# A change to a kernel

A Trainium2 kernel in raw Bass. Each change is traced through the code before it is run; then its result is given, and at the end why.

## The inputs

From the reference program:

~~~python
kernel_name = 'mk_xattn_ffn_d2_seqx_r8_fd53e4'
~~~

The reference program's inputs, by name, type and shape:

~~~text
x: float32 [4, 256, 256]
ctx_1024: float32 [4, 256, 128]
fside_BxSx2_0: float32 [4, 256, 2]
L0_xattn_in_proj_w: float32 [256, 128]
L0_xattn_conv_w: float32 [256, 1, 4]
L0_xattn_conv_b: float32 [256]
L0_xattn_x_proj_w: float32 [40, 256]
L0_xattn_dt_proj_w: float32 [256, 8]
L0_xattn_dt_proj_b: float32 [256]
L0_xattn_A_log: float32 [256, 16]
L0_xattn_D: float32 [256]
L0_ffn_w_gate: float32 [8, 256]
L0_ffn_w1: float32 [8, 704, 256]
L0_ffn_w2: float32 [8, 256, 704]
L0_ffn_w3: float32 [8, 704, 256]
L1_xattn_Wq: float32 [256, 256]
L1_xattn_Wkv: float32 [128, 512]
L1_xattn_Wout: float32 [256, 256]
L1_xattn_bout: float32 [256]
L1_ffn_ln_w: float32 [256]
L1_ffn_ln_b: float32 [256]
L1_ffn_W1: float32 [1024, 256]
L1_ffn_b1: float32 [1024]
L1_ffn_W2: float32 [256, 1024]
L1_ffn_b2: float32 [256]
~~~

## The kernel

This version passes the check below. Parts that the changes do not touch are left out, as marked.

~~~python
from contextlib import ExitStack
from functools import partial
import numpy as np
import concourse.bass as bass
from concourse import mybir
P = 128
B, L, H = 4, 256, 256
T = B * L
NT = T // P
CTX = 128
DI, NST, DTR, TAPS = 256, 16, 8, 4
ND = DI // P
PADL = L + TAPS - 1
E, I = 8, 704
IC = I // 2
KI = (I + P - 1) // P
SLOT_TILES = (2 * T + E * (P - 1)) // P
NHEAD, HD = 32, 8
HPU = 4
UNITS = B * NHEAD // HPU
HS = 32
F = 4 * H
# ... lines 23 to 29 stand in the diff
I32, U32 = mybir.dt.int32, mybir.dt.uint32
ALU = mybir.AluOpType
ACT = mybir.ActivationFunctionType
AX = mybir.AxisListType
LOG1P = ((1.0093576, 1.1060659), (-0.08225361, 3.257479), (-1.4247395, 2.7021122), (-2.3216915, 0.43240824))
LOG1P_SCALE = 0.0052326242
def _columns(*sizes):
    at, out = 0, {}
# ... lines 38 to 41 left out
MIX, MIX_N = _columns(("in_proj", DI), ("x_proj", ND * (96 + DTR)), ("conv_w", ND * TAPS),
                      ("conv_b", ND), ("dt_b", ND), ("skip", ND), ("a_log", ND * NST))
CON, CON_N = _columns(("ident", P), ("lut", LUTN), ("lut_key", LUTN), ("expert_order", NT * E),
# ... lines 45 to 47 left out
ROUTE, ROUTE_N = _columns(("w_gate", 2 * E), ("pos", NT * 8), ("wkv", 2 * H))
FILLED = 3
# ... lines 50 to 58 stand in the diff
    def peeled(r):
        for s, stage in stages:
            if 0 <= r - s < count:
                stage(r - s, (r - s) % turn)
    for r in range(first):
        peeled(r)
    if loops:
        with eng.Fori(0, loops) as v:
            for j in range(turn):
                for s, stage in stages:
                    stage(v * turn + (first + j - s), (first + j - s) % turn)
    for r in range(first + turn * loops, count + late):
        peeled(r)
def unrolled(count, stages):
    for r in range(count + max(late for late, _ in stages)):
        for late, stage in stages:
            if 0 <= r - late < count:
                stage(r - late)
def build(nc, x, ctx_t, mix, dt_proj, route, w13, w2, late, ffn_w1, ffn_w2, con, con16, bc_select, ident_b, out,
# ... lines 78 to 80 left out
    with ExitStack() as ctx:
        def sb(name, shape, dt=F32):
# ... lines 83 to 85 left out
        ps = ctx.enter_context(nc.psum_tensor("ps", [P, 8, 512], F32))
        xa = sb("resid", [P, NT, H])
        zrow = sb("zeros", [P, H])
        xn = sb("normed", [P, NT, H])
        ctxt = sb("ctx_t", [P, T])
        mixp = sb("mix_params", [P, MIX_N])
        dtp = sb("dt_proj", [P, DI])
        routep = sb("route_params", [P, ROUTE_N])
        cons = sb("constants", [P, CON_N])
        cons16 = sb("constants16", [P, 3 * P], F16)
        identb = sb("ident_b", [P, P], BF16)
        w1q = sb("w1_quant_t", [P, 2, F], BF16)
        w2q = sb("w2_quant_t", [P, F // P, H], BF16)
        stats = sb("stats", [P, NT, 6])
        mv = sb("mean_var", [P, NT, 2])
        sd = sb("deviation", [P, NT])
        rs = sb("inv_deviation", [P, NT])
        gate_w = sb("gate_weights", [P, 2, NT])
        slots_i = sb("slots", [P, 2, NT], I32)
        tile_expert = sb("tile_expert", [P, SLOT_TILES + 1], I32)
        ang = sb("angles", [P, 2 * NT * 8])
        ang2 = sb("angles_reduced", [P, 2 * NT * 8])
        sin8 = sb("signed_sin", [P, NT * 8])
        rope_s = sb("rope_scratch", [P, H])
        W13E = 2 * 2 * I
        W2E = KI * H
        weights = sb("weights", [P, E * (W13E + W2E)])
        work = sb("work", [P, 8000])
        w13s = weights[:, 0:E * W13E].rearrange("p (e m k n) -> p e m k n", e=E, m=2, k=2)
        w13h = weights[:, 0:E * W13E].bitcast(F16).rearrange("p (e m k n two) -> p e m k n two", e=E, m=2, k=2, two=2)
        chunks = weights[:, 0:E * W13E].rearrange("p (i n) -> p i n", n=SPLIT)
        chunks_h = weights[:, 0:E * W13E].bitcast(F16).rearrange("p (i n two) -> p i n two", n=SPLIT, two=2)
        NSPLIT = E * W13E // SPLIT
        w2s = weights[:, E * W13E:].rearrange("p (e j n) -> p e j n", e=E, j=KI)
        class Carve:
            def __init__(self, base, at=0):
                self.base, self.at = base, at
            def __call__(self, n, dt=F32):
                words = n if dt in (F32, I32, U32) else (n + 1) // 2
                got = self.base[:, self.at:self.at + words]
                self.at += words
                assert self.at <= self.base.shape[1], (self.at, self.base.shape)
                return got if dt == F32 else got.bitcast(dt)
        def col(table, tensor, name, a=0, b=None):
            lo, hi = table[name]
            return tensor[:, lo + a:(hi if b is None else lo + b)]
        ident = col(CON, cons, "ident")
        ident16, before16, ones16 = (cons16[:, i * P:(i + 1) * P] for i in range(3))
        EARLY = 5
# ... lines 135 to 141 left out
        state = [c(T) for _ in range(4)]
        mixed_y = [c(T) for _ in range(ND)]
        acoef = c(ND * NST)
        c = Carve(work)
        crow = [c(T) for _ in range(2)]
        dtl = c(T)
        c2 = Carve(weights, EARLY * W13E + 16 * P)
        c2.at = EARLY * W13E + 16 * P + T // 2 + 3 * ND * T
# ... lines 150 to 153 left out
        sp_squares += [sp_abs, Carve(work, 4 * T)(ND * T).rearrange("p (d t) -> p d t", d=ND)]
        c3b = Carve(work, 3 * T)
# ... lines 156 to 163 stand in the diff
        zero_pad, proj_mm, proj_copied, conv_done, u_done = map(
            sem, ("zero_pad", "proj_mm", "proj_copied", "conv_done", "u_done"))
        xproj_mm, bc_top, dtl_copied, dt_mm, sp_parts, bc_split, dt_ready, a_ready = map(
            sem, ("xproj_mm", "bc_top", "dtl_copied", "dt_mm", "sp_parts", "bc_split", "dt_ready", "a_ready"))
        b_mm, c_mm, c_copied, decay_done, drive_done, scan_done, prod_done, y_mm = map(
            sem, ("b_mm", "c_mm", "c_copied", "decay_done", "drive_done", "scan_done", "prod_done", "y_mm"))
        gate_done, gated, yt_mm, mixed = map(sem, ("gate_done", "gated", "yt_mm", "mixed"))
        xnt_mm, xnt_copied, logit_mm, picked, rank_mm, slots_ready, scattered = map(
            sem, ("xnt_mm", "xnt_copied", "logit_mm", "picked", "rank_mm", "slots_ready", "scattered"))
        wt_mm, wt_copied, wquant = map(sem, ("wt_mm", "wt_copied", "wquant"))
        row_in = [sem(f"row_in{i}") for i in range(2)]
        row_out = [sem(f"row_out{i}") for i in range(2)]
        row_mm, rowt_copied, up_mm, silu_done, h_done, ht_mm, ht_copied, down_mm, down_copied = map(
# ... lines 177 to 180 left out
        stack_zero, v_copied, roped, cast_hi, stacked, q_mm, rope_tab, sin_done = map(
            sem, ("stack_zero", "v_copied", "roped", "cast_hi", "stacked", "q_mm", "rope_tab", "sin_done"))
        k_mm, v_mm, k_saved, v_saved, k_roped, rope_step, sin_signed, stack_ones = map(
            sem, ("k_mm", "v_mm", "k_saved", "v_saved", "k_roped", "rope_step", "sin_signed", "stack_ones"))
        q_raw, pq_step, stacked_late, vst_zero = map(sem, ("q_raw", "pq_step", "stacked_late", "vst_zero"))
        y_saved = sem("y_saved")
# ... lines 187 to 201 left out
        rt_lut = c(NT * LUTN)
        mask16 = c(NT * E, F16)
        small = [c(NT) for _ in range(6)]
        cum = c(4 * E)
# ... lines 206 to 234 stand in the diff
        late_end = c.at
        qst = c(UNITS * 2 * P, F16).rearrange("p (u t r) -> p u t r", u=UNITS, t=2)
        kst = c(UNITS * 2 * P, F16).rearrange("p (u t r) -> p u t r", u=UNITS, t=2)
        vst = c(UNITS * 2 * P).rearrange("p (u t r) -> p u t r", u=UNITS, t=2)
# ... lines 239 to 266 left out
        gqt = [c(F, BF16).rearrange("p (k t) -> p k t", k=F // P) for _ in range(2)]
# ... lines 268 to 280 stand in the diff
            return st.rearrange("p (b g) t (j r) -> p b g t j r", b=B, r=HS)[:, t // 2, :, t % 2]
        @block.sync
        def _(sp):
            sp.dma_start(ctxt[:], ctx_t).then_inc(in_mix, 16)
            sp.dma_start(mixp[:], mix).then_inc(in_mix, 16)
            sp.dma_start(dtp[96:96 + DTR, :], dt_proj).then_inc(in_mix, 16)
# ... lines 287 to 292 left out
            if upto >= 2:
                def load_w13(e, loaded=in_w13):
                    sp.dma_start(w13s[:, e].rearrange("p m k n -> p (m k n)"), w13[e]).then_inc(loaded, 16)
                def load_w2(e):
                    sp.dma_start(w2s[:, e].rearrange("p j n -> p (j n)"), w2[e]).then_inc(in_w2, 16)
                for e in range(EARLY):
                    load_w13(e)
                sp.wait_ge(zero_pad, 3)
# ... lines 301 to 324 stand in the diff
            if upto < 4:
                sp.wait_ge([None, mixed, combined, attn_done][upto], [None, B, NT, NT][upto])
                sp.dma_start(out.rearrange("(t p) h -> p t h", p=P), xa[:]).then_inc(out_done, 16)
                sp.wait_ge(out_done, 16)
            else:
# ... lines 330 to 333 left out
                sp.wait_ge(out_done, 16 * NT)
        @block.gpsimd
        def _(pool):
            nc.gpsimd.memset(xpad[:, :, :, 0:TAPS - 1], 0.0).then_inc(zero_pad, 1)
# ... lines 338 to 361 stand in the diff
                ins.then_inc(rope_step, 1)
                pool.wait_ge(rope_step, steps[0])
            pool.wait_ge(k_saved, NT // 2)
            pool.wait_ge(sin_signed, 1)
# ... lines 366 to 459 left out
        def _(pe):
# ... lines 461 to 484 left out
            def spread(k):
# ... lines 486 to 495 left out
                last.then_inc(c_mm, 1)
            def add_y(k):
# ... lines 498 to 516 stand in the diff
                for half in halves:
                    pe.wait_ge(ln_out, seen - (NT // 2 if half == 0 else 0))
                    for k in range(2):
                        for t in range(4):
# ... lines 521 to 527 stand in the diff
                for k in range(2):
# ... lines 529 to 534 left out
            for t in range(NT - 1):
                after = NT - 1 - t
                mm(ps[:, 1, (t + 1) * E:NT * E], ones16,
                   mask16[:, t * E:(t + 1) * E].unsqueeze(1).broadcast_to([P, after, E]),
                   start=False, stop=(t == NT - 2), skip_group_check=True)
# ... lines 540 to 571 stand in the diff
            def turn_rows(i, b):
                pe.wait_ge(row_in[b], (i // 2) * 16 + 16 if isinstance(i, int) else (i - b) * 8 + 16)
                need(pe, row_low, i)
                for k in range(2):
                    last = nc.tensor.transpose(ps[:, 6, k * P:(k + 1) * P], xg[b][:, k * P:(k + 1) * P], ident)
# ... lines 577 to 582 stand in the diff
                for m in range(2):
# ... lines 584 to 609 left out
                last.then_inc(down_mm, 1)
# ... lines 611 to 619 stand in the diff
                        last = mm(ps[:, 4 + g, (t % 2) * H:(t % 2 + 1) * H], xnt3[:, k, t * P:(t + 1) * P],
# ... lines 621 to 765 left out
        def _(act):
            A = nc.scalar.activation
            ln_tiles = [0]
            def deviation(first=0, last=NT):
                ln_tiles[0] += last - first
                act.wait_ge(ln_mv, ln_tiles[0])
                A(sd[:, first:last], mv[:, first:last, 1], ACT.Sqrt, bias=eps_t).then_inc(ln_sd, 1)
            eps_t = EPS
            deviation()
            for d in range(ND):
                act.wait_ge(proj_mm, d + 1)
                for h in range(2):
                    A(xpad[:, d, 2 * h:2 * h + 2, TAPS - 1:], ps[:, 2 * d + h, :].rearrange("p (b l) -> p b l", b=2),
                      ACT.Copy).then_inc(proj_copied, 1)
# ... lines 780 to 785 stand in the diff
            A(bcst[0:96, :], ps[0:96, 4:6, :], ACT.Copy).then_inc(bc_top, 1)
            A(acoef, col(MIX, mixp, "a_log"), ACT.Exp).then_inc(act_step, 1)
            act.wait_ge(act_step, 1)
            A(acoef, acoef, ACT.Copy, scale=-1.0).then_inc(a_ready, 1)
            for d in range(ND):
                act.wait_ge(dt_mm, d + 1)
                v = ps[:, 2 * d:2 * d + 2, :]
                bias = col(MIX, mixp, "dt_b", d, d + 1)
# ... lines 794 to 801 left out
            def decays(k):
                d, n = k // NST, k % NST
                if k == 0:
                    act.wait_ge(dt_ready, ND)
                need(act, scan_done, k - 3)
# ... lines 807 to 889 stand in the diff
                A(silu_h[b].rearrange("p (h n) -> p h n", h=2), ps[:, 0:2, 0:IC], ACT.Silu,
                  scale=1.0 / WSCALE).then_inc(silu_done, 1)
            def copy_ht(i, b):
                act.wait_ge(ht_mm, 2 * i + 1)
                need(act, down_mm, i - 1)
                A(ht[b][:, 0:3, :], ps[:, 4, 0:3 * P], ACT.Copy).then_inc(ht_copied, 1)
# ... lines 896 to 901 left out
            def cast_tile(st, src, second, t):
                dst = of_units(st, t)
                src = src.rearrange("p (g j r) -> p g j r", g=8, r=HD)
                A(dst[:, :, :, 0:8], src, ACT.Copy).then_inc(cast_hi, 1)
                A(dst[:, :, :, second:second + 8], src, ACT.Copy).then_inc(cast_hi, 1)
            act.wait_ge(down_mm, SLOT_TILES)
            A(vst.rearrange("p u t r -> p (u t) r"), ident.unsqueeze(1).broadcast_to([P, 2 * UNITS, P]), ACT.Copy,
              scale=0.0).then_inc(vst_zero, 1)
            act.wait_ge(stack_ones, 1)
# ... lines 911 to 928 stand in the diff
                act.wait_ge(roped, t + 1)
# ... lines 930 to 939 left out
            def exps(n, b, heads):
                need(act, pv_mm, n - 1)
                for j in heads:
                    act.wait_ge(s_mm, HPU * n + (j + 1))
                    A(pexp[b % 2][:, 2 * j * L:2 * (j + 1) * L], ps[:, 4 + j % 2, :], ACT.Exp,
                      scale=float(1.0 / np.sqrt(HD))).then_inc(exp_done, 1)
# ... lines 946 to 989 left out
        def _(dve):
            v = nc.vector
            chain = [0]
            def link(ins):
                chain[0] += 1
                ins.then_inc(ln_chain, 1)
                dve.wait_ge(ln_chain, chain[0])
            sums, rounds, outs = [0], [0], [0]
            def ln_sums(src, t):
                sums[0] += 1
                v.bn_stats(stats[:, t, :], src[:, t, :]).then_inc(ln_stats, 1)
            def ln_moments(tiles=range(NT)):
                rounds[0] += 1
# ... lines 1003 to 1014 stand in the diff
                                    ALU.mult).then_inc(ln_out, 1)
                if sums_too:
                    for i, t in enumerate(tiles):
                        dve.wait_ge(ln_out, outs[0] - len(tiles) + i + 1)
                        ln_sums(dst, t)
# ... lines 1020 to 1073 left out
            def save_y(d):
                dve.wait_ge(y_mm, (d + 1) * NST)
                v.scalar_tensor_tensor(out=mixed_y[d], in0=u[:, d, :], scalar=col(MIX, mixp, "skip", d, d + 1),
                                       in1=ps[:, 6:8, :].rearrange("p a n -> p (a n)"), op0=ALU.mult, op1=ALU.add) \
                    .then_inc(y_saved, 1)
            def first_y(k):
# ... lines 1080 to 1112 stand in the diff
                link(v.tensor_scalar(am, am, 2.0 ** -100, None, ALU.max))
                link(v.tensor_scalar(e2.bitcast(I32), am.bitcast(I32), 0x7F800000, None, ALU.bitwise_and))
                link(v.tensor_scalar(inv.bitcast(I32), e2.bitcast(I32), -1.0, float(0x7F000000 + (6 << 23)),
                                     ALU.mult, ALU.add))
                link(v.tensor_scalar(sc, e2, 1.0 / 64, None, ALU.mult))
            def mx_quant(dst, src, y, scr, nb):
                def blocks(a):
                    return a.rearrange("p (n k) -> p n k", k=BLK)
                mx_scales(scr, blocks(src))
                _, _, inv, sc = scr
                link(v.tensor_tensor(blocks(y), blocks(src), inv.unsqueeze(2).broadcast_to([P, nb, BLK]), ALU.mult))
                link(v.tensor_scalar(y, y, MAGIC, -MAGIC, ALU.add, ALU.add))
# ... lines 1125 to 1136 stand in the diff
                return a.rearrange("p (t e) -> p t e", t=NT)
            def over(a):
                return a.unsqueeze(2).broadcast_to([P, NT, E])
            m_, k2_, ev, den, rec_, _ = small
# ... lines 1141 to 1151 left out
            link(v.tensor_tensor(v3(oh2), v3(key2), over(m_), ALU.is_equal))
# ... lines 1153 to 1167 stand in the diff
            link(v.tensor_scalar(tiles, tiles, MAGIC, -MAGIC, ALU.add, ALU.add))
            link(v.tensor_tensor_scan(upto_, col(CON, cons, "ones"), tiles, 0.0, ALU.mult, ALU.add))
            link(v.tensor_tensor(before, upto_, tiles, ALU.subtract))
            link(v.scalar_tensor_tensor(out=v3(pe_), in0=before.unsqueeze(1).broadcast_to([P, NT, E]),
                                        scalar=float(P), in1=v3(ps[:, 1, 0:NT * E]), op0=ALU.mult, op1=ALU.add))
# ... lines 1173 to 1187 stand in the diff
            link(v.tensor_scalar(ang2[:], ang2[:], -MAGIC, None, ALU.add))
# ... lines 1189 to 1194 stand in the diff
                need(dve, ht_mm, 2 * i - 2)
# ... lines 1196 to 1198 left out
            def rest_of_rows(i, b):
# ... lines 1200 to 1214 stand in the diff
                v.memset(kst.rearrange("p u t (j r) -> p (u t j) r", r=HS)[:, :, 24:25], -1.0).then_inc(stack_ones, 1)
            def low_halves(st, src, t, seen, low):
                dst = of_units(st, t)
# ... lines 1218 to 1360 left out
    lut = np.floor(np.exp(key / 128.0) * 65536)
    freq = np.array([1.0, 1.0, 0.01, 0.01] * 2, np.float32)
    before = np.triu(np.ones((P, P)), 1)
# ... lines 1364 to 1399 left out
~~~

## The check

Each version is built for the chip and then run in the instruction-level simulator with its race detector on. The run must end, and the outputs must be finite and agree with the reference within bounds. A version can fail by a data race, a semaphore race, a deadlock, NaN or inf, wrong values, a read of memory that it has not written, or a refusal by the build. The simulator fills memory that was never written with NaN and refuses most reads of bytes that still belong to an earlier tile.

## Change 1, to the kernel above

~~~diff
--- before.py
+++ after.py
@@ -23,7 +23,8 @@
 BLK = 32
 LUTN = 129
 WSCALE = 256.0
-SPLIT = 1024
+SPLIT = 704
+SCANNED = 3
 EPS = 1e-5
 MAGIC = 12582912.0
 F32, BF16, F16 = mybir.dt.float32, mybir.dt.bfloat16, mybir.dt.float16
@@ -50,9 +51,9 @@
 def need(eng, sem, value):
     if not isinstance(value, int) or value > 0:
         eng.wait_ge(sem, value)
-def skewed(eng, count, stages, turn=2):
+def skewed(eng, count, stages, turn=2, peel=0):
     late = max(s for s, _ in stages)
-    first = late + late % 2 + turn
+    first = max(late + late % 2 + turn, peel)
     loops = (count - first) // turn
     if loops < 2:
         loops = 0
@@ -156,8 +157,10 @@
         rem = c3b(T)
         in_x, in_mix, in_misc, in_con, in_late, in_ffnw, out_done, zeroed = map(
             sem, ("in_x", "in_mix", "in_misc", "in_con", "in_late", "in_ffnw", "out_done", "zeroed"))
-        in_w13, in_w13_next, in_w2, w_scaled, w_hi, w_lo_dve, w_lo_pool, w_placed, row_low = map(
-            sem, ("in_w13", "in_w13_next", "in_w2", "w_scaled", "w_hi", "w_lo_dve", "w_lo_pool", "w_placed", "row_low"))
+        in_w13, in_w13_late, in_w2, w_scaled, w_hi, w_lo, w_placed, row_low = map(
+            sem, ("in_w13", "in_w13_late", "in_w2", "w_scaled", "w_hi", "w_lo", "w_placed", "row_low"))
+        last_prod, gated_first, gates_done, sqrt_ready, silu_ready, scatter_issued = map(
+            sem, ("last_prod", "gated_first", "gates_done", "sqrt_ready", "silu_ready", "scatter_issued"))
         in_ffn2 = sem("in_ffn2")
         ln_stats, ln_mv, ln_sd, ln_out, ln_chain = map(sem, ("ln_stats", "ln_mv", "ln_sd", "ln_out", "ln_chain"))
         dve_step, act_step = sem("dve_step"), sem("act_step")
@@ -206,29 +209,30 @@
         texp = c((SLOT_TILES + 1) * E)
         xnt_at = c.at
         xnt = c(2 * T).rearrange("p (k t) -> p k t", k=2)
-        fwq = c(2 * T, BF16)
-        fw_scr = [c(64) for _ in range(4)]
         c = Carve(work, xnt_at)
         xg = [c(H) for _ in range(2)]
         xgt = [[c(2 * P, F16) for _ in range(2)] for _ in range(2)]
         silu_h = [c(I) for _ in range(2)]
         hbuf = [c(I) for _ in range(2)]
-        vraw = c(NT * H).rearrange("p (t h) -> p t h", t=NT)
+        fw_raw = c(2 * F)
+        c = Carve(dtp)
+        fw_scr = [c(64) for _ in range(4)]
         c = Carve(work)
         ht = [c(KI * P).rearrange("p (j s) -> p j s", j=KI) for _ in range(2)]
         yrow = [c(H) for _ in range(2)]
         assert c.at <= xnt_at
-        W2_LATE = 5
-        fw_raw = [weights[:, E * W13E + W2_LATE * W2E + m * 2048:E * W13E + W2_LATE * W2E + (m + 1) * 2048]
-                  for m in range(2)]
-        split_at = work.shape[1] - 5 * SPLIT // 2
-        c = Carve(work, split_at)
-        rounded = [c(SPLIT, F16) for _ in range(5)]
-        SPLIT_POOL = range(5, 16)
-        SPLIT_DVE = [i for i in range(NSPLIT) if i not in SPLIT_POOL]
-        PRE_FROM, PRE_EARLY, PRE_TO = SPLIT_POOL[0] * SPLIT, EARLY * W13E, (SPLIT_POOL[-1] + 1) * SPLIT
-        PRE = (PRE_EARLY - PRE_FROM) // NST
-        assert PRE * NST == PRE_EARLY - PRE_FROM and PRE_TO <= (EARLY + 1) * W13E
+        rounded = [Carve(work, 4 * T + 64 + b * SPLIT // 2)(SPLIT, F16) for b in range(5)]
+        rounded_late = Carve(mixp)(SPLIT, F16)
+        STEPS = ND * NST
+        PER = W13E // SPLIT
+        NSCAN = SCANNED * PER
+        assert PER * SPLIT == W13E
+        PIECES = [("scale", 0), ("round", 0)]
+        for i in range(1, NSCAN):
+            PIECES += [("scale", i), ("round", i), ("place", i - 1)]
+        PIECES.append(("place", NSCAN - 1))
+        PIECE_AT = [3 + p * 28 // len(PIECES) for p in range(len(PIECES))]
+        ROUND_AT = {i: PIECE_AT[p] for p, (what, i) in enumerate(PIECES) if what == "round"}
         c = Carve(weights)
         gat = [[c(H) for _ in range(2)] for _ in range(4)]
         late_s = c(LATE_N)
@@ -268,13 +272,13 @@
         fs = [[c(F // BLK) for _ in range(4)] for _ in range(2)]
         f2 = [c(H, BF16) for _ in range(2)]
         r4 = [c(H, BF16) for _ in range(2)]
-        STEPS = ND * NST
         def driven(k):
             return ps[:, 2 * (k % 2):2 * (k % 2) + 2, :]
         bank16 = [ps[:, b, :].bitcast(F16) for b in range(8)]
         bankb = [ps[:, b, :].bitcast(BF16) for b in range(8)]
         block = ctx.enter_context(nc.Block())
         QN = 2
+        QUANT_FROM = 9
         VB, KB = (6, 7, 0, 3), (1, 2, 4, 5)
         QD = 2
         def of_units(st, t):
@@ -301,24 +305,22 @@
                 sp.dma_start(routed.rearrange("(i p) h -> p i h", p=P),
                              zrow[:].unsqueeze(1).broadcast_to([P, SLOT_TILES, H])).then_inc(zeroed, 16)
                 sp.wait_ge(mixed, B)
-                sp.dma_start(fw_raw[0], ffn_w1).then_inc(in_ffnw, 16)
-                load_w13(EARLY, in_w13_next)
-                sp.dma_start(fw_raw[1], ffn_w2).then_inc(in_ffn2, 16)
-                for e in range(EARLY + 1, E):
-                    load_w13(e)
-                for e in range(W2_LATE):
+                for e in range(EARLY, E):
+                    load_w13(e, in_w13_late)
+                for e in range(E):
                     load_w2(e)
-                sp.wait_ge(wquant, QN)
-                for e in range(W2_LATE, E):
-                    load_w2(e)
+                sp.dma_start(fw_raw, ffn_w1).then_inc(in_ffnw, 16)
                 sp.wait_ge(scattered, 32 * NT)
                 def load_rows(i, b):
                     need(sp, row_mm, i - 1)
                     sp.dma_start(xg[b], routed[bass.ds(i * P, P), :]).then_inc(row_in[b], 16)
+                    if isinstance(i, int) and i == QUANT_FROM + 7:
+                        sp.wait_ge(wquant, 1)
+                        sp.dma_start(fw_raw, ffn_w2).then_inc(in_ffn2, 16)
                 def store_rows(i, b):
                     sp.wait_ge(down_copied, i + 1)
                     sp.dma_start(expert_out[bass.ds(i * P, P), :], yrow[b]).then_inc(row_out[b], 16)
-                skewed(sp, SLOT_TILES, [(0, load_rows), (3, store_rows)])
+                skewed(sp, SLOT_TILES, [(0, load_rows), (3, store_rows)], peel=QUANT_FROM + 8)
             if upto >= 3:
                 sp.wait_ge(down_mm, SLOT_TILES)
                 sp.dma_start(late_s, late).then_inc(in_late, 16)
@@ -338,24 +340,47 @@
             nc.gpsimd.memset(bcst, 0.0).then_inc(zero_pad, 1)
             nc.gpsimd.memset(zrow[:], 0.0).then_inc(zero_pad, 1)
             def times_c(k):
-                pool.wait_ge(c_copied, k + 1)
-                pool.wait_ge(scan_done, k + 1)
-                nc.gpsimd.tensor_tensor(state[k % 4], state[k % 4], crow[k % 2], ALU.mult).then_inc(prod_done, 1)
-            unrolled(STEPS, [(0, times_c)])
+                if k < STEPS - 1:
+                    pool.wait_ge(c_copied, k + 1)
+                    pool.wait_ge(scan_done, k + 1)
+                if k < STEPS - 1:
+                    nc.gpsimd.tensor_tensor(state[k % 4], state[k % 4], crow[k % 2], ALU.mult).then_inc(prod_done, 1)
+            def low_w(k):
+                for i in range(NSCAN):
+                    if ROUND_AT[i] == k:
+                        pool.wait_ge(w_hi, i + 1)
+                        nc.gpsimd.tensor_tensor(chunks_h[:, i, :, 1], chunks[:, i, :], rounded[i % 5], ALU.subtract) \
+                          .then_inc(w_lo, 1)
+            def gate_first(k):
+                if k == NST + 3:
+                    pool.wait_ge(y_saved, 1)
+                    pool.wait_ge(gate_done, 1)
+                    yb = mixed_y[0].rearrange("p (b l) -> p b l", b=B)
+                    nc.gpsimd.tensor_tensor(yb, yb, xn[:].rearrange("p (b e) l -> p b e l", e=ND)[:, :, 0, :],
+                                            ALU.mult).then_inc(gated_first, 1)
+            unrolled(STEPS, [(0, times_c), (0, low_w), (0, gate_first)])
             if upto < 2:
                 return
-            for i in SPLIT_POOL:
-                pool.wait_ge(w_hi, i + 1)
-                nc.gpsimd.tensor_tensor(chunks_h[:, i, :, 1], chunks[:, i, :], rounded[i % 5], ALU.subtract) \
-                  .then_inc(w_lo_pool, 1)
             pool.wait_ge(zeroed, 16)
-            pool.wait_ge(slots_ready, 1)
             pool.wait_ge(ln_out, 2 * NT)
-            for t in range(NT):
-                for s in range(2):
+            for s in range(2):
+                pool.wait_ge(slots_ready, s + 1)
+                for t in range(NT):
                     pool.indirect_dma_start(
                         routed, bass.IndirectOffsetOnAxis(ap=slots_i[:, s, t:t + 1].bitcast(U32), axis=0),
                         xn[:, t, :], None).then_inc(scattered, 16)
+            nc.gpsimd.memset(rope_s[:, 0:4], 0.0).then_inc(scatter_issued, 1)
+            pool.wait_ge(gates_done, 1)
+            pool.wait_ge(y_saved, ND)
+            for i in range(NSCAN, NSPLIT):
+                pool.wait_ge(w_scaled, NSCAN + i // PER - SCANNED + 1)
+                nc.gpsimd.tensor_copy(rounded_late, chunks[:, i, :]).then_inc(w_hi, 1)
+                pool.wait_ge(w_hi, i + 1)
+                nc.gpsimd.tensor_tensor(chunks_h[:, i, :, 1], chunks[:, i, :], rounded_late, ALU.subtract) \
+                  .then_inc(w_lo, 1)
+                pool.wait_ge(w_lo, i + 1)
+                nc.gpsimd.tensor_copy(chunks_h[:, i, :, 0], rounded_late).then_inc(w_placed, 1)
+                pool.wait_ge(w_placed, i + 1)
             steps = [0]
             def rope_link(ins):
                 steps[0] += 1
@@ -498,19 +523,31 @@
                 n = k % NST
                 if k == NST:
                     pe.wait_ge(y_saved, 1)
-                pe.wait_ge(prod_done, k + 1)
+                if k < STEPS - 1:
+                    pe.wait_ge(prod_done, k + 1)
                 for h in range(2):
+                    if k == STEPS - 1:
+                        pe.wait_ge(last_prod, h + 1)
                     last = mm(ps[:, 6 + h, :], ident, state[k % 4][:, h * 512:(h + 1) * 512],
                               start=(n == 0), stop=(n == NST - 1))
                 last.then_inc(y_mm, 1)
             unrolled(STEPS, [(0, spread), (2, add_y)])
-            pe.wait_ge(gated, ND)
+            def turn_y(b, d):
+                for h in range(2):
+                    last = nc.tensor.transpose(ps[:, b, h * H + d * P:h * H + (d + 1) * P],
+                                               mixed_y[d][:, b * L + h * P:b * L + (h + 1) * P], ident)
+                return last
+            def hold_array(count):
+                for _ in range(count):
+                    mm(ps[:, 7, :], ident16, ident16.unsqueeze(1).broadcast_to([P, 4, P]), start=True, stop=True,
+                       skip_group_check=True)
+            pe.wait_ge(scan_done, STEPS)
+            pe.wait_ge(gated_first, 1)
             for b in range(B):
-                for h in range(2):
-                    for d in range(ND):
-                        last = nc.tensor.transpose(ps[:, b, h * H + d * P:h * H + (d + 1) * P],
-                                                   mixed_y[d][:, b * L + h * P:b * L + (h + 1) * P], ident)
-                last.then_inc(yt_mm, 1)
+                turn_y(b, 0)
+            pe.wait_ge(gated, 1)
+            for b in range(B):
+                turn_y(b, 1).then_inc(yt_mm, 1)
             if upto < 2:
                 return
             def transpose_normed(dst_banks, seen, halves=(0, 1)):
@@ -521,7 +558,9 @@
                             last = nc.tensor.transpose(ps[:, dst_banks + 2 * k + half, t * P:(t + 1) * P],
                                                        xn[:, half * 4 + t, k * P:(k + 1) * P], ident)
                         last.then_inc(xnt_mm, 1)
+            hold_array(8)
             pe.wait_ge(mixed, B)
+            hold_array(8)
             transpose_normed(4, 2 * NT)
             for t in range(NT):
                 pe.wait_ge(xnt_copied, 2 + t // 4 * 2)
@@ -540,32 +579,25 @@
             for t in range(NT):
                 last = mm(ps[:, 2, 0:E], ones16, mask16[:, t * E:(t + 1) * E], start=(t == 0), stop=(t == NT - 1))
             last.then_inc(rank_mm, 1)
-            def turn_weights(m):
-                pe.wait_ge(wquant, m + 1)
-                need(pe, wt_copied, 2 * m)
+            def turn_weights(m, bank):
                 for q in range(2):
                     for t in range(8):
-                        src = fwq[:, t * H + q * P:t * H + (q + 1) * P] if m == 0 else \
-                            fwq[:, q * F + t * P:q * F + (t + 1) * P]
-                        last = nc.tensor.transpose(bankb[4 + q][:, t * P:(t + 1) * P], src, identb[:])
+                        src = w1q[:, t // 4, (t % 4) * H + q * P:(t % 4) * H + (q + 1) * P] if m == 0 else \
+                            w2q[:, q * 4 + t // 2, (t % 2) * P:(t % 2 + 1) * P]
+                        last = nc.tensor.transpose(bankb[bank + q][:, t * P:(t + 1) * P], src, identb[:])
                     last.then_inc(wt_mm, 1)
             def project_ctx(g, bank, first, done):
                 for t in range(2 * g, 2 * g + 2):
                     last = mm(ps[:, bank, (t % 2) * H:(t % 2 + 1) * H], ctxt[:, t * P:(t + 1) * P],
                               col(ROUTE, routep, "wkv", first, first + H), start=True, stop=True)
                 last.then_inc(done, 1)
-            turn_weights(0)
+            pe.wait_ge(slots_ready, 1)
             for g in range(NT // 2):
-                project_ctx(g, VB[g], H, v_mm)
-            pe.wait_ge(slots_ready, 1)
-            project_ctx(0, KB[0], 0, k_mm)
-            project_ctx(1, KB[1], 0, k_mm)
-            turn_weights(1)
-            pe.wait_ge(wt_copied, 2 * QN)
-            project_ctx(2, KB[2], 0, k_mm)
-            project_ctx(3, KB[3], 0, k_mm)
+                project_ctx(g, KB[g], 0, k_mm)
+            pe.wait_ge(scattered, 32 * NT)
+            hold_array(12)
+            pe.wait_ge(slots_ready, 3)
             pe.wait_ge(k_saved, NT // 2)
-            pe.wait_ge(w_placed, NSPLIT)
             pe.wait_ge(in_w2, 16 * E)
             def expert_of(i):
                 return pe.value_load(tile_expert[0:1, bass.ds(i, 1)], min_val=0, max_val=E - 1)
@@ -577,6 +609,7 @@
                 last.then_inc(row_mm, 1)
             def up(i, b):
                 e = expert_of(i)
+                pe.wait_ge(w_placed, e * PER + PER)
                 pe.wait_ge(row_low, i + 1)
                 need(pe, h_done, i)
                 parts = ((0, 0), (0, 1), (1, 0))
@@ -611,9 +644,17 @@
             skewed(pe, SLOT_TILES, [(2, turn_h), (0, turn_rows), (1, up), (2, down)])
             if upto < 3:
                 return
+            for g in range(NT // 2):
+                project_ctx(g, g, H, v_mm)
+            pe.wait_ge(wquant, QN)
+            pe.wait_ge(down_copied, SLOT_TILES)
+            for m in range(QN):
+                turn_weights(m, 4 + 2 * m)
             pe.wait_ge(in_late, 16)
-            pe.wait_ge(down_copied, SLOT_TILES)
+            pe.wait_ge(v_copied, NT)
             def project_q(g):
+                if g == 0:
+                    pe.wait_ge(wt_copied, 2 * QN)
                 pe.wait_ge(xnt_copied, 6 + g // 2 * 2)
                 for t in range(2 * g, 2 * g + 2):
                     for k in range(2):
@@ -780,6 +821,8 @@
             for d in range(ND):
                 act.wait_ge(conv_done, d + 1)
                 A(u[:, d, :], conv[:, d, :], ACT.Silu, bias=col(MIX, mixp, "conv_b", d, d + 1)).then_inc(u_done, 1)
+            act.wait_ge(ln_out, NT)
+            A(xn[:], xn[:], ACT.Silu).then_inc(gate_done, 1)
             act.wait_ge(xproj_mm, 1)
             A(dtl[96:96 + DTR, :], ps[96:96 + DTR, 4:6, :], ACT.Copy).then_inc(dtl_copied, 1)
             act.wait_ge(zero_pad, 2)
@@ -807,83 +850,60 @@
                 A(decay[k % 4], dts[:, d, :], ACT.Exp, scale=acoef[:, n + d * NST:n + d * NST + 1]) \
                     .then_inc(decay_done, 1)
             def copy_c(k):
+                if k == STEPS - 1:
+                    return
                 act.wait_ge(c_mm, k + 1)
                 need(act, prod_done, k - 1)
                 A(crow[k % 2], ps[:, 4:6, :], ACT.Copy).then_inc(c_copied, 1)
-            def prescale(k):
-                if k == 0:
-                    act.wait_ge(in_w13, 16 * EARLY)
-                if k % ND == 0:
-                    words = weights[:, k // ND * PRE + PRE_FROM:(k // ND + 1) * PRE + PRE_FROM]
-                    A(words, words, ACT.Copy, scale=WSCALE).then_inc(w_scaled, 1)
-            unrolled(STEPS, [(0, decays), (0, copy_c), (0, prescale)] if upto >= 2 else [(0, decays), (0, copy_c)])
-            act.wait_ge(ln_out, NT)
-            A(xn[:], xn[:], ACT.Silu).then_inc(gate_done, 1)
+            def split_w(k):
+                for (what, i), at in zip(PIECES, PIECE_AT):
+                    if at != k:
+                        continue
+                    if what == "scale":
+                        if i == 0:
+                            act.wait_ge(in_w13, 16 * EARLY)
+                        A(chunks[:, i, :], chunks[:, i, :], ACT.Copy, scale=WSCALE).then_inc(w_scaled, 1)
+                    elif what == "round":
+                        act.wait_ge(w_scaled, i + 1)
+                        need(act, w_placed, i - 4)
+                        A(rounded[i % 5], chunks[:, i, :], ACT.Copy).then_inc(w_hi, 1)
+                    else:
+                        act.wait_ge(w_lo, i + 1)
+                        A(chunks_h[:, i, :, 0], rounded[i % 5], ACT.Copy).then_inc(w_placed, 1)
+            unrolled(STEPS, [(0, decays), (0, copy_c), (0, split_w)] if upto >= 2 else [(0, decays), (0, copy_c)])
             if upto < 2:
                 return
-            def round_w(i):
-                if (i + 1) * SPLIT <= (EARLY + 1) * W13E:
-                    act.wait_ge(in_w13, 16 * EARLY)
-                else:
-                    act.wait_ge(in_w13, 16 * (E - 1))
-                need(act, w_placed, i - 4)
-                if i in SPLIT_POOL:
-                    act.wait_ge(w_scaled, NST + int((i + 1) * SPLIT > PRE_EARLY))
-                A(rounded[i % 5], chunks[:, i, :], ACT.Copy, scale=1.0 if i in SPLIT_POOL else WSCALE) \
-                    .then_inc(w_hi, 1)
-            def place_w(first, last):
-                for i in range(first, last):
-                    if i in SPLIT_DVE:
-                        act.wait_ge(w_lo_dve, SPLIT_DVE.index(i) + 1)
-                    else:
-                        act.wait_ge(w_lo_pool, SPLIT_POOL.index(i) + 1)
-                    A(chunks_h[:, i, :, 0], rounded[i % 5], ACT.Copy).then_inc(w_placed, 1)
-                    if i + 5 < NSPLIT:
-                        round_w(i + 5)
-            for i in range(5):
-                round_w(i)
-            place_w(0, 7)
+            A(sd[:, 0:1], ident[:, 0:1], ACT.Sqrt, bias=eps_t).then_inc(sqrt_ready, 1)
             def copy_normed(dst, bank, seen, steps=range(4)):
                 for i in steps:
                     half, k = i // 2, i % 2
                     act.wait_ge(xnt_mm, seen + i + 1)
                     A(dst[:, k, half * 512:(half + 1) * 512], ps[:, bank + 2 * k + half, :], ACT.Copy) \
                         .then_inc(xnt_copied, 1)
-            deviation()
+            act.wait_ge(sqrt_ready, 1)
+            for half in range(2):
+                deviation(half * NT // 2, (half + 1) * NT // 2)
             copy_normed(xnt, 4, 0)
-            place_w(7, 8)
-            act.wait_ge(in_w13_next, 16)
-            A(weights[:, PRE_EARLY:PRE_TO], weights[:, PRE_EARLY:PRE_TO], ACT.Copy, scale=WSCALE) \
-                .then_inc(w_scaled, 1)
-            place_w(8, 12)
-            for m, dst in enumerate((w1q, w2q)):
-                for q in range(2):
-                    act.wait_ge(wt_mm, 2 * m + q + 1)
-                    if m == 0:
-                        A(w1q[:, q, :], bankb[4 + q], ACT.Copy).then_inc(wt_copied, 1)
-                    else:
-                        A(w2q[:, :, q * P:(q + 1) * P], bankb[4 + q].rearrange("p (t r) -> p t r", r=P),
-                          ACT.Copy).then_inc(wt_copied, 1)
-                if m == 0:
-                    place_w(12, SPLIT_POOL[-1] + 1)
-            place_w(SPLIT_POOL[-1] + 1, NSPLIT)
-            act.wait_ge(w_placed, NSPLIT)
-            for g in range(NT // 2):
-                act.wait_ge(v_mm, g + 1)
-                A(vraw[:, 2 * g:2 * g + 2, :], ps[:, VB[g], :], ACT.Copy).then_inc(v_saved, 1)
+            for e in range(SCANNED, E):
+                if e == EARLY:
+                    act.wait_ge(in_w13_late, 16 * (E - EARLY))
+                words = weights[:, e * W13E:(e + 1) * W13E]
+                A(words, words, ACT.Copy, scale=WSCALE).then_inc(w_scaled, 1)
+            act.wait_ge(rope_tab, 1)
+            A(ang[:], ang2[:], ACT.Sin).then_inc(sin_done, 1)
+            act.wait_ge(sqrt_ready, 1)
+            A(sd[:, 0:1], ident[:, 0:1], ACT.Silu).then_inc(silu_ready, 1)
             act.wait_ge(scattered, 32 * NT)
             for g in range(NT // 2):
                 act.wait_ge(k_mm, g + 1)
                 A(xn[:, 2 * g:2 * g + 2, :], ps[:, KB[g], :], ACT.Copy).then_inc(k_saved, 1)
-            act.wait_ge(slots_ready, 1)
+            act.wait_ge(gates_done, 1)
+            act.wait_ge(slots_ready, 3)
             act.wait_ge(logit_mm, 1)
             def copy_rows(i, b):
                 act.wait_ge(row_mm, i + 1)
                 need(act, up_mm, 2 * i - 2)
                 A(xgt[b][0], ps[:, 6, 0:2 * P], ACT.Copy).then_inc(rowt_copied, 1)
-                if isinstance(i, int) and i == 0:
-                    act.wait_ge(rope_tab, 1)
-                    A(ang[:], ang2[:], ACT.Sin).then_inc(sin_done, 1)
             def silus(i, b):
                 act.wait_ge(up_mm, 2 * i + 1)
                 need(act, h_done, i - 1)
@@ -911,18 +931,31 @@
             act.wait_ge(k_roped, NT)
             for t in range(NT):
                 cast_tile(kst, xn[:, t, :], 8, t)
-            def stack_v(first, last):
-                for t in range(first, last):
-                    A(of_units(vst, t)[:, :, :, 0:HD], vraw[:, t, :].rearrange("p (g j r) -> p g j r", g=8, r=HD),
+            def stack_v(g):
+                act.wait_ge(v_mm, g + 1)
+                for t in range(2):
+                    A(of_units(vst, 2 * g + t)[:, :, :, 0:HD],
+                      ps[:, g, t * H:(t + 1) * H].rearrange("p (g j r) -> p g j r", g=8, r=HD),
                       ACT.Copy).then_inc(v_copied, 1)
+            def copy_weights():
+                for m, dst in enumerate((w1q, w2q)):
+                    act.wait_ge(wt_mm, 2 * m + 2)
+                    for q in range(2):
+                        if m == 0:
+                            A(w1q[:, q, :], bankb[4 + q], ACT.Copy).then_inc(wt_copied, 1)
+                        else:
+                            A(w2q[:, :, q * P:(q + 1) * P], bankb[6 + q].rearrange("p (t r) -> p t r", r=P),
+                              ACT.Copy).then_inc(wt_copied, 1)
             def save_q(g):
                 act.wait_ge(q_mm, g + 1)
                 A(rope_a[:, 2 * g * H:2 * (g + 1) * H], ps[:, 4 + g, :], ACT.Copy).then_inc(q_raw, 1)
             act.wait_ge(vst_zero, 1)
-            act.wait_ge(v_saved, NT // 2)
-            stack_v(0, NT)
+            for g in range(NT // 2):
+                stack_v(g)
             for half in range(2):
                 deviation(half * NT // 2, (half + 1) * NT // 2)
+                if half == 0:
+                    copy_weights()
                 copy_normed(xnt3, 0, 4, (2 * half, 2 * half + 1))
             act.wait_ge(stack_zero, 1)
             for t in range(QD):
@@ -1003,12 +1036,12 @@
                 dve.wait_ge(ln_stats, sums[0])
                 for t in tiles:
                     v.bn_aggr(mv[:, t, :], stats[:, t, :]).then_inc(ln_mv, 1)
-            def ln_scale(tiles):
-                dve.wait_ge(ln_sd, rounds[0])
+            def ln_scale(tiles, back=0):
+                dve.wait_ge(ln_sd, rounds[0] - back)
                 at = slice(tiles[0], tiles[-1] + 1)
                 link(v.reciprocal(rs[:, at], sd[:, at]))
-            def ln_apply(src, dst, tiles=range(NT), sums_too=False):
-                ln_scale(tiles)
+            def ln_apply(src, dst, tiles=range(NT), sums_too=False, back=0):
+                ln_scale(tiles, back)
                 for t in tiles:
                     outs[0] += 1
                     v.tensor_scalar(dst[:, t, :], src[:, t, :], mv[:, t, 0:1], rs[:, t:t + 1], ALU.subtract,
@@ -1080,33 +1113,34 @@
                 if k == NST + 1:
                     save_y(0)
             unrolled(STEPS, [(0, drives), (0, scans), (0, first_y)])
-            def rests(chunk_numbers):
-                for i in chunk_numbers:
-                    dve.wait_ge(w_hi, i + 1)
-                    v.scalar_tensor_tensor(out=chunks_h[:, i, :, 1], in0=chunks[:, i, :], scalar=WSCALE,
-                                           in1=rounded[i % 5], op0=ALU.mult, op1=ALU.subtract).then_inc(w_lo_dve, 1)
-            if upto >= 2:
-                rests(SPLIT_DVE[:2])
+            dve.wait_ge(c_mm, STEPS)
+            dve.wait_ge(scan_done, STEPS)
+            for h in range(2):
+                st = state[(STEPS - 1) % 4][:, h * 512:(h + 1) * 512]
+                v.tensor_tensor(st, st, ps[:, 4 + h, :], ALU.mult).then_inc(last_prod, 1)
             save_y(ND - 1)
             dve.wait_ge(gate_done, 1)
             dve.wait_ge(y_saved, ND)
-            for d in range(ND):
-                yb = mixed_y[d].rearrange("p (b l) -> p b l", b=B)
-                v.tensor_tensor(yb, yb, xn[:].rearrange("p (b e) l -> p b e l", e=ND)[:, :, d, :], ALU.mult) \
-                    .then_inc(gated, 1)
-            for b in range(B):
+            yb = mixed_y[1].rearrange("p (b l) -> p b l", b=B)
+            v.tensor_tensor(yb, yb, xn[:].rearrange("p (b e) l -> p b e l", e=ND)[:, :, 1, :], ALU.mult) \
+                .then_inc(gated, 1)
+            def add_mixed(b):
                 dve.wait_ge(yt_mm, b + 1)
                 v.tensor_tensor(xa[:, 2 * b:2 * b + 2, :].rearrange("p a h -> p (a h)"),
                                 xa[:, 2 * b:2 * b + 2, :].rearrange("p a h -> p (a h)"), ps[:, b, :], ALU.add) \
                     .then_inc(mixed, 1)
+            for half in range(2):
+                for b in range(2 * half, 2 * half + 2):
+                    add_mixed(b)
+                for b in range(2 * half, 2 * half + 2):
+                    dve.wait_ge(mixed, b + 1)
+                    for t in range(2 * b, 2 * b + 2):
+                        ln_sums(xa, t)
+                ln_moments(range(half * NT // 2, (half + 1) * NT // 2))
             if upto < 2:
                 return
-            rests(SPLIT_DVE[2:SPLIT_POOL[0]])
-            dve.wait_ge(mixed, B)
-            for t in range(NT):
-                ln_sums(xa, t)
-            ln_moments()
-            ln_apply(xa, xn)
+            for half in range(2):
+                ln_apply(xa, xn, range(half * NT // 2, (half + 1) * NT // 2), back=1 - half)
             def mx_scales(scr, amax_in):
                 am, e2, inv, sc = scr
                 link(v.tensor_reduce(am, amax_in, AX.X, ALU.max, apply_absolute_value=True))
@@ -1125,12 +1159,21 @@
                 return v.scalar_tensor_tensor(out=blocks(dst), in0=blocks(y), scalar=127.0,
                                               in1=sc.unsqueeze(2).broadcast_to([P, nb, BLK]), op0=ALU.min,
                                               op1=ALU.mult)
-            def quant_weights(m):
-                dve.wait_ge((in_ffnw, in_ffn2)[m], 16)
-                if m:
-                    dve.wait_ge(wt_mm, 2 * m)
-                mx_quant(fwq, fw_raw[m], fw_raw[m], fw_scr, 64).then_inc(wquant, 1)
-            quant_weights(0)
+            def quant_weights(m, step):
+                dst = (w1q, w2q)[m].rearrange("p a b -> p (a b)").rearrange("p (n k) -> p n k", k=BLK)
+                raw = fw_raw.rearrange("p (n k) -> p n k", k=BLK)
+                _, _, inv, sc = fw_scr
+                if step == 0:
+                    dve.wait_ge((in_ffnw, in_ffn2)[m], 16)
+                    mx_scales(fw_scr, raw)
+                elif step == 1:
+                    link(v.tensor_tensor(raw, raw, inv.unsqueeze(2).broadcast_to([P, 64, BLK]), ALU.mult))
+                elif step == 2:
+                    link(v.tensor_scalar(fw_raw, fw_raw, MAGIC, -MAGIC, ALU.add, ALU.add))
+                else:
+                    v.scalar_tensor_tensor(out=dst, in0=raw, scalar=127.0,
+                                           in1=sc.unsqueeze(2).broadcast_to([P, 64, BLK]), op0=ALU.min,
+                                           op1=ALU.mult).then_inc(wquant, 1)
             dve.wait_ge(logit_mm, 1)
             li, sh, key, key2, oh1, oh2, pe_, tmp = rt[:8]
             def v3(a):
@@ -1153,15 +1196,6 @@
             v.tensor_tensor(mask16, oh1, oh2, ALU.add).then_inc(picked, 1)
             link(v.tensor_tensor(tmp, oh2, sh, ALU.mult))
             link(v.tensor_reduce(k2_, v3(tmp), AX.X, ALU.add))
-            lt = rt_lut.rearrange("p (t n) -> p t n", t=NT)
-            link(v.tensor_tensor(lt, col(CON, cons, "lut_key").unsqueeze(1).broadcast_to([P, NT, LUTN]),
-                                 k2_.unsqueeze(2).broadcast_to([P, NT, LUTN]), ALU.is_equal))
-            link(v.tensor_tensor(lt, lt, col(CON, cons, "lut").unsqueeze(1).broadcast_to([P, NT, LUTN]), ALU.mult))
-            link(v.tensor_reduce(ev, lt, AX.X, ALU.add))
-            link(v.tensor_scalar(den, ev, 65536.0, None, ALU.add))
-            link(v.reciprocal(rec_, den))
-            link(v.tensor_scalar(gate_w[:, 0, :], rec_, 65536.0, None, ALU.mult))
-            link(v.tensor_tensor(gate_w[:, 1, :], rec_, ev, ALU.mult))
             dve.wait_ge(rank_mm, 1)
             tiles, upto_, before = cum[:, 0:E], cum[:, E:2 * E], cum[:, 2 * E:3 * E]
             link(v.tensor_scalar(tiles, ps[:, 2, 0:E], 1.0 / P, (P - 1.0) / P - 0.5 + 0.5 / P, ALU.mult, ALU.add))
@@ -1173,15 +1207,17 @@
             for s, oh in enumerate((oh1, oh2)):
                 link(v.tensor_tensor(tmp, oh, pe_, ALU.mult))
                 link(v.tensor_reduce(m_, v3(tmp), AX.X, ALU.add))
-                link(v.tensor_copy(slots_i[:, s, :], m_))
+                v.tensor_copy(slots_i[:, s, :], m_).then_inc(slots_ready, 1)
+                if s == 0:
+                    dve.wait_ge(slots_ready, 1)
             tx = texp.rearrange("p (i e) -> p i e", e=E)
             link(v.tensor_tensor(tx, col(CON, cons, "tile_index").unsqueeze(2).broadcast_to([P, SLOT_TILES + 1, E]),
                                  upto_.unsqueeze(1).broadcast_to([P, SLOT_TILES + 1, E]), ALU.is_ge))
             te = rt_lut[:, 0:SLOT_TILES + 1]
             link(v.tensor_reduce(te, tx, AX.X, ALU.add))
-            v.tensor_scalar(tile_expert[:], te, float(E - 1), None, ALU.min).then_inc(slots_ready, 1)
-            quant_weights(1)
-            rests(SPLIT_DVE[SPLIT_POOL[0]:])
+            link(v.tensor_scalar(tile_expert[:], te, float(E - 1), None, ALU.min))
+            dve.wait_ge(slots_ready, 2)
+            v.memset(m_, 0.0).then_inc(slots_ready, 1)
             link(v.tensor_tensor(ang[:, 0:64], col(ROUTE, routep, "pos"), col(CON, cons, "freq"), ALU.mult))
             link(v.tensor_scalar(ang[:, 64:128], ang[:, 0:64], float(np.pi / 2), None, ALU.add))
             link(v.tensor_scalar(ang2[:], ang[:], float(1 / (2 * np.pi)), MAGIC, ALU.mult, ALU.add))
@@ -1189,6 +1225,20 @@
             link(v.scalar_tensor_tensor(out=ang2[:], in0=ang2[:], scalar=float(-2 * np.pi), in1=ang[:], op0=ALU.mult,
                                         op1=ALU.add))
             v.tensor_scalar(ang2[:], ang2[:], 3.1415925, -3.1415925, ALU.min, ALU.max).then_inc(rope_tab, 1)
+            dve.wait_ge(scatter_issued, 1)
+            lt = rt_lut.rearrange("p (t n) -> p t n", t=NT)
+            link(v.tensor_tensor(lt, col(CON, cons, "lut_key").unsqueeze(1).broadcast_to([P, NT, LUTN]),
+                                 k2_.unsqueeze(2).broadcast_to([P, NT, LUTN]), ALU.is_equal))
+            link(v.tensor_tensor(lt, lt, col(CON, cons, "lut").unsqueeze(1).broadcast_to([P, NT, LUTN]), ALU.mult))
+            link(v.tensor_reduce(ev, lt, AX.X, ALU.add))
+            link(v.tensor_scalar(den, ev, 65536.0, None, ALU.add))
+            link(v.reciprocal(rec_, den))
+            link(v.tensor_scalar(gate_w[:, 0, :], rec_, 65536.0, None, ALU.mult))
+            link(v.tensor_tensor(gate_w[:, 1, :], rec_, ev, ALU.mult))
+            dve.wait_ge(sin_done, 1)
+            v.tensor_tensor(sin8[:], ang[:, 0:64], col(CON, cons, "rope_sign"), ALU.mult).then_inc(sin_signed, 1)
+            dve.wait_ge(sin_signed, 1)
+            v.memset(ev, 0.0).then_inc(gates_done, 1)
             def gate_h(i, b):
                 dve.wait_ge(up_mm, 2 * i + 2)
                 dve.wait_ge(silu_done, i + 1)
@@ -1200,15 +1250,15 @@
                 dve.wait_ge(rowt_copied, i + 1)
                 need(dve, up_mm, 2 * i - 2)
                 v.tensor_tensor(xgt[b][1], ps[:, 6, 0:2 * P], xgt[b][0], ALU.subtract).then_inc(row_low, 1)
-                if isinstance(i, int) and i == 0:
-                    dve.wait_ge(sin_done, 1)
-                    v.tensor_tensor(sin8[:], ang[:, 0:64], col(CON, cons, "rope_sign"), ALU.mult) \
-                        .then_inc(sin_signed, 1)
             def copy_down(i, b):
                 dve.wait_ge(down_mm, i + 1)
                 need(dve, row_out[b], (i // 2) * 16 if isinstance(i, int) else (i - b) * 8)
                 v.tensor_scalar(yrow[b], ps[:, 7, 0:H], 1.0 / WSCALE, None, ALU.mult).then_inc(down_copied, 1)
-            skewed(dve, SLOT_TILES, [(0, rest_of_rows), (1, gate_h), (2, copy_down)])
+            def quants(i, b):
+                for m in range(QN):
+                    if 0 <= i - QUANT_FROM - 9 * m < 4:
+                        quant_weights(m, i - QUANT_FROM - 9 * m)
+            skewed(dve, SLOT_TILES, [(0, rest_of_rows), (1, gate_h), (1, quants), (2, copy_down)], peel=SLOT_TILES)
             if upto >= 3:
                 dve.wait_ge(down_mm, SLOT_TILES)
                 link(v.memset(kst.rearrange("p u t r -> p (u t r)").bitcast(U32), 0))
~~~

### Trace

1. Hunks in order.
- SPLIT 704, SCANNED 3; `skewed` gains `peel`.
- Semaphores: `in_w13_late`, `w_lo`, `last_prod`, `gated_first`, `gates_done`, `sqrt_ready`, `silu_ready`, `scatter_issued` in; four out.
- Carves: `fw_raw` replaces `vraw` in `work`; `fw_scr` in `dtp`; `rounded` at 4T+64; `rounded_late` in `mixp`; a PIECES schedule.
- Sync: late w13, w2 and `fw_raw` loads; `ffn_w2` inside the row loop.
- Pool: no last product, `low_w`, `gate_first`, scatters per slot, late splitting.
- PE: `last_prod`, two-part `turn_y`, `hold_array` on bank 7, V after the rows, weight turns in banks 4-7, `w_placed` in `up`.
- Act: early gate Silu, `split_w`, expert scaling, table warmers, V straight from PSUM.
- DVE: last product, halved LN, `quant_weights` in four steps, gates after the scatters, a fully peeled row loop.

2. Numbers. W13E = 2816, PER = 4, NSCAN = 12, NSPLIT = 32, SLOT_TILES = 3064//128 = 23. PIECES has 2+33+1 = 36 entries; place 11 is p=35 at k = 3+27 = 30; round 11 is p=33 at k = 28. All pieces fall inside the 32 steps.

3. Can the scan-time split deadlock? Act at step k does decays, `copy_c`, then its pieces. Place i-1 waits `w_lo` ≥ i, from Pool's `low_w` at ROUND_AT[i-1], a step no later than Act's. Pool at that step first needs `c_copied` and `scan_done` of that step, and Act has already issued that step's decay and copy. Trip i=0: scale and round at k=3, place 0 (p=4) at k=6. Last: round 11 at 28, place at 30. `need(act, w_placed, i - 4)` frees `rounded[i % 5]` after place i-5. No cycle.

4. Do the split buffers hit live data? `rounded` covers words 4160 to 5920 of `work`. `sp_squares` at 4T is softplus scratch; `decays(0)` waits `dt_ready` before any piece. `crow` ends at 2048, `rem` at 4096. The printed carves leave no live overlap.

5. The last step. Pool stops at k=30, so `prod_done` reaches 31; PE waits for it only `if k < STEPS - 1`. Act returns from `copy_c(31)`. DVE waits `c_mm` 32 and `scan_done` 32, multiplies `state[3]` halves by banks 4 and 5; PE waits `last_prod` h+1 and then accumulates into 6+h. A VectorE instruction may have one PSUM input, and this has one. `save_y(1)` waits `y_mm` 32. Counts agree.

6. Early gate. `A(xn[:], xn[:], ACT.Silu)` overwrites `xn`. Could PE still need it? PE reads `xn` only in `transpose_normed`, after its wait for `mixed`, and Act has waited `ln_out` NT for DVE's writes. `gate_first` at k=19 waits `y_saved` 1, produced by DVE at k=17 after `y_mm` 16; PE's `add_y(16)` asks for the same. PE turns `mixed_y[0]` after `gated_first` and `scan_done` 32, so banks 0-3 are no longer read as drives. `ln_apply` rewrites `xn` after DVE's `yt_mm` wait, and PE was behind `gated_first`: Pool's read is ordered too.

7. `hold_array` writes bank 7. `save_y(1)` read it before `gated`, which PE waited for. The second call is before the transposes to 4-7, the third before `down`; no other engine reads bank 7 in those spans. The output is 512 fp32, one bank as the Trainium skill's PSUM page requires.

8. LN halves. `ln_mv` 8, 12, 16 against `ln_tiles` 12, 16. `rounds` is 3 after both moments; `back=1-half` gives `ln_sd` waits 2 and 3, Act having incremented 1, 2, 3. The Sqrt warmer writes `sd[:, 0:1]` and `act.wait_ge(sqrt_ready, 1)` precedes the deviations. The Silu warmer follows `rope_tab`, which DVE issues after its reciprocals.

9. Routing. `slots_ready` 1 and 2 come from the slot copies, 3 from a memset after `tile_expert` is linked. Pool scatters s=0 on 1 and s=1 on 2; PE loads `tile_expert` after 3. K goes to banks 1, 2, 4, 5 after `slots_ready` 1, by when DVE has read banks 1 and 2 and Act has copied 4 and 5. Cycle question: DVE waits `scatter_issued` (Pool) and `sin_done` (Act); Pool's memset needs only the slots, `zeroed` and `ln_out`; Act's Sin needs `rope_tab`, earlier on DVE. `lt` reuses `rt_lut` after `te` was linked; `k2_` is not rewritten in between; Act writes `ht` only after `gates_done`.

10. Late splits. `w_scaled` for i=12 is 13, for i=31 is 17; Act gives 12 + 5 = 17. The scales from expert 5 on wait `in_w13_late` 48, three DMAs. `w_hi` and `w_placed` have Act increments up to 12, then Pool. Can Pool's reach 13 while Act's place 11 is outstanding? ScalarE is strict FIFO, place 11 precedes `decays(31)`, and Pool starts after `gates_done`, downstream of that scan. The mixture is ordered. `rounded_late` is 352 words of `mixp`, over in_proj and x_proj; `skip` lies past word 464.

11. `up` waits `e * PER + PER`: e=0 needs 4, e=7 needs 32, supplied by Act up to 12 and then by Pool, without any PE dependency. Runtime wait values already appear, as in `(i - b) * 8 + 16`.

12. `fw_raw` sits at `xnt_at`+512+512+1408+1408, 2048 words, the size and place of `vraw`, so it fits. Its first load follows `mixed` B, and `rounded` reads end before `decays(31)`, on which `mixed` depends. It does not meet `xg`, `silu_h` or `hbuf`.

13. Quantising in the loop. DVE with peel 23 gets loops = 0, so every `link` count is static. m=0 runs at i=9..12, m=1 at 18..21. Sync: first = 17, loops = 3, so r=16 is peeled and `load_rows(16)` waits `wquant` 1. DVE reaches it at r=13, before it; `copy_down(11)` needs `row_out[1]` 80, row 9, stored at sync r=12. m=1 waits `in_ffn2` at r=19. No cycle, and the reload follows the last read of `fw_raw`. `fw_scr` is 256 words, exactly `dtp`.

14. Weight turns. m=0 flat index (t//4)·1024 + (t%4)·256 + q·128 = t·256 + q·128, as before; m=1 (q·4+t//2)·256 + (t%2)·128 = q·1024 + t·128, as before. Act overwrites the source only after `wt_mm` 2m+2, both q. PE waits `down_copied` 23 before banks 4-7, and `project_q(0)` waits `wt_copied` 4.

15. V lands in banks 0-3 after `down` of tile 22, which follows that tile's gating. Act reads bank g after `v_mm` g+1; PE waits `v_copied` 8 before moving on. Act's order is stack_v, deviation, copy_weights, copy_normed; PE emits `wt_mm` before its `v_copied` wait, so neither blocks. Whether an omitted line still uses `vraw`, or carves over `ctxt`, is not printed.

16. Weighing. No fault followed from the printed lines. The riskiest new access is the overwrite of `w1q`/`w2q` in place, closed by `act.wait_ge(wt_mm, 2 * m + 2)`; next is the `ffn_w2` reload, closed by `sp.wait_ge(wquant, 1)`. The remaining doubt is in omitted lines and the two-engine semaphores. The forecast is a pass.

Verdict before the run: it passes the check (chance of passing: 76 in 100).

### Result

The version passed the check. It also gave the right result on a Trainium2 chip.

## Why change 1 passed

A near version failed with a semaphore race:

~~~text
SemaphoreRace: DVE (I-5565) waits for semaphore $160 scattered >= 224, which can be met by Pool (I-357) (incremented it to 16), Pool (I-360) (incremented it to 32), Pool (I-363) (incremented it to 48), Pool (I-366) (incremented it to 64), Pool (I-369) (incremented it to 80), Pool (I-372) (incremented it to 96), Pool (I-375) (incremented it to 112), Pool (I-378) (incremented it to 128), Pool (I-382) (incremented it to 144), Pool (I-385) (incremented it to 160), Pool (I-388) (incremented it to 176), Pool (I-391) (incremented it to 192), Pool (I-394) (incremented it to 208), Pool (I-397) (incremented it to 224) and also by Pool (I-363) (incremented it to 48), Pool (I-366) (incremented it to 64) [cut]
~~~

From that version to this one:

~~~diff
--- before.py
+++ after.py
@@ -160,6 +160,6 @@
         in_w13, in_w13_late, in_w2, w_scaled, w_hi, w_lo, w_placed, row_low = map(
             sem, ("in_w13", "in_w13_late", "in_w2", "w_scaled", "w_hi", "w_lo", "w_placed", "row_low"))
-        last_prod, gated_first, gates_done, sqrt_ready, silu_ready = map(
-            sem, ("last_prod", "gated_first", "gates_done", "sqrt_ready", "silu_ready"))
+        last_prod, gated_first, gates_done, sqrt_ready, silu_ready, scatter_issued = map(
+            sem, ("last_prod", "gated_first", "gates_done", "sqrt_ready", "silu_ready", "scatter_issued"))
         in_ffn2 = sem("in_ffn2")
         ln_stats, ln_mv, ln_sd, ln_out, ln_chain = map(sem, ("ln_stats", "ln_mv", "ln_sd", "ln_out", "ln_chain"))
@@ -370,4 +370,5 @@
                         routed, bass.IndirectOffsetOnAxis(ap=slots_i[:, s, t:t + 1].bitcast(U32), axis=0),
                         xn[:, t, :], None).then_inc(scattered, 16)
+            nc.gpsimd.memset(rope_s[:, 0:4], 0.0).then_inc(scatter_issued, 1)
             pool.wait_ge(gates_done, 1)
             pool.wait_ge(y_saved, ND)
@@ -1225,5 +1226,5 @@
                                         op1=ALU.add))
             v.tensor_scalar(ang2[:], ang2[:], 3.1415925, -3.1415925, ALU.min, ALU.max).then_inc(rope_tab, 1)
-            dve.wait_ge(scattered, 16 * (2 * NT - 2))
+            dve.wait_ge(scatter_issued, 1)
             lt = rt_lut.rearrange("p (t n) -> p t n", t=NT)
             link(v.tensor_tensor(lt, col(CON, cons, "lut_key").unsqueeze(1).broadcast_to([P, NT, LUTN]),
~~~

The easiest place to break was the point where DVE holds back the gate arithmetic until Pool's scatters are under way. `NT` = 8, so 16 indirect DMAs each add 16 to `scattered`, 256 in all. The near version waited at `16 * (2 * NT - 2)` = 224, or 14 of 16. DMAs complete independently, as the Trainium skill's DMA page says, so different sets of increments can reach 224. The message reports this: DVE (I-5565), `scattered >= 224`, met by one list of Pool increments "and also by" another.

This version waits on `scatter_issued`, whose one printed increment is `nc.gpsimd.memset(rope_s[:, 0:4], 0.0).then_inc(scatter_issued, 1)`, after the scatters in Pool's program. It says that the scatters were issued, not that they landed. That is enough: the printed gate lines write `lt`, `ev`, `den`, `rec_` and `gate_w`, while the scatters use `xn`, `slots_i` and `routed`. The printed waits that need landed rows keep `32 * NT` = 256, which needs every increment.

The deciding rule, one set of increments per wait, comes from the message. Harm from the near version on a chip: not run, unlikely by those operands.

The trace in hindsight. Step 1's "four out" is a miscount: the diff drops three declared semaphores, `in_w13_next`, `w_lo_dve` and `w_lo_pool`, while `v_saved` stays declared and only loses its printed uses. Step 11's "without any PE dependency" holds only for PE's row loop, since `gates_done` and `y_saved` rest on earlier PE work. Neither slip touches the verdict. Step 9 came nearest to the deciding point: it took `scatter_issued` only as a possible cycle ("Pool's memset needs only the slots") and closed that. It never asked whether issue without completion suffices, nor why the other `scattered` waits stand at the full 256. Step 10 did the same kind of work for `w_hi` and `w_placed`, raised by two engines, and ordered them through `gates_done`. The simulator's pass settles step 16's doubt over "two-engine semaphores", and step 15's over a leftover use of `vraw`, for that check; the right result on the chip agrees. Step 15 rested on left-out lines and said so.

To carry over. When a change makes an engine wait on a semaphore that several DMAs raise, check that the threshold is the full total of its increments, or that each increment it leaves out, a later one too, is ordered after the wait or after the increments that it counts. For mere issue order, look for one increment by a later instruction of the issuing engine, and check that the work behind it touches nothing that the DMAs use.
